# A change to a kernel

A Trainium2 kernel in raw Bass. Each change is traced through the code before it is run; then its result is given, and at the end why.

## The inputs

The reference program's inputs, by name, type and shape:

~~~text
L0_attn_x: float32 [1, 2048, 256]
L0_attn_Wqkv: float32 [256, 768]
L0_attn_Wlr: float32 [256, 12]
L0_attn_Wm: float32 [256, 4]
L0_attn_bm: float32 [4]
L0_attn_Ws: float32 [256, 4]
L0_attn_bs: float32 [4]
L0_attn_Wo: float32 [256, 256]
L0_attn_w0: float32 [4, 64, 64]
L0_attn_w1: float32 [4, 64, 64]
L0_attn_w2: float32 [4, 64, 64]
L0_attn_o_norm_g: float32 [64]
L0_attn_qk_scale: float32 [256, 2]
L0_attn_qk_offset: float32 [256, 2]
L0_ffn_gate_w: float32 [32, 256]
L0_ffn_gate_bias: float32 [32]
L0_ffn_fc1_w: float32 [128, 256]
L0_ffn_fc2_w: float32 [256, 128]
L0_ffn_w1: float32 [32, 128, 128]
L0_ffn_w2: float32 [32, 128, 128]
L0_ffn_shared_up_w: float32 [512, 256]
L0_ffn_shared_down_w: float32 [256, 512]
~~~

## The kernel

This version passes the check below. Parts that the changes do not touch are left out, as marked.

~~~python
from contextlib import ExitStack
import concourse.bass as bass
from concourse import mybir
ALU = mybir.AluOpType
ACT = mybir.ActivationFunctionType
F32 = mybir.dt.float32
AX_X = mybir.AxisListType.X
P = 128
D = 256
KT = D // P
HD = 64
NH = 4
G = 2
AHD = 128
NAH = D // AHD
E = 32
NG = 4
EPG = E // NG
SH = 512
SC = SH // P
EU = 4
NU = E // EU
W0, W2, W1 = range(3)
LR_INV = -4.600165812166012
ATT_SCALE = AHD ** -0.5
ROUTED_SCALE = 2.5
NEG = -1e30
TAKEN = -2e30
NS = [(4.0848, -6.8946, 2.927), (3.9505, -6.3029, 2.6377), (3.7418, -5.5913, 2.3037),
      (2.8769, -3.1427, 1.2046), (2.8366, -3.0525, 1.2012)]
NI = len(NS)
LR, MOM, SCL, GATE, SMALL = 0, 12, 16, 20, 52
class Expect:
    def __init__(self, eng, sem, name, first=1, step=1):
        self.eng, self.sem, self.step = eng, sem, step
        self.reg = eng.alloc_register(name)
        eng.reg_mov(self.reg, first)
    def wait(self, skip=0):
        self.eng.wait_ge(self.sem, self.reg)
        self.eng.reg_add(self.reg, self.reg, self.step + skip)
def build(nc, x, wqkv, wlr, wm, bm, ws, bs, wo, w0, w1, w2, og, qks, qko, gateT, gbias, fc1T, fc2T,
          e1T, e2T, upT, downT, ident_d, bdones_d, masks_d, out):
    T = x.shape[0]
    NT = T // P
    LAST = NT - 1
    with ExitStack() as ctx:
        def sb(name, shape):
            return ctx.enter_context(nc.sbuf_tensor(name, shape, F32))
        def bank(name):
            return ctx.enter_context(nc.psum_tensor(name, [P, 512], F32))
        def sem(name):
            return ctx.enter_context(nc.semaphore(name))
# ... lines 53 to 56 left out
        up_s = sb("up_s", [P, KT, SH])
        down_s = sb("down_s", [P, SC, D])
        e1_s = sb("e1_s", [P, E, P])
        e2_s = sb("e2_s", [P, E, P])
# ... lines 61 to 74 left out
        WBD = [sb(f"WBD{g}", [P, 3, P]) for g in range(G)]
        WT = [sb(f"WT{g}", [P, 3, P]) for g in range(G)]
        Mom = [sb(f"Mom{g}", [P, 3, HD]) for g in range(G)]
        nrm = [sb(f"nrm{g}", [P, 3]) for g in range(G)]
        X = [sb(f"X{g}", [P, 3, HD]) for g in range(G)]
        aX = [sb(f"aX{g}", [P, 3, HD]) for g in range(G)]
        XT = [sb(f"XT{g}", [HD, 3, P]) for g in range(G)]
# ... lines 82 to 144 left out
        xlT = sb("xlT", [P, P])
        ur = sb("ur", [P, SC, P])
        us = sb("us", [P, SC, P])
        hr = [sb(f"hr{b}", [P, EU, P]) for b in range(2)]
        hq = [sb(f"hq{b}", [P, EU, P]) for b in range(2)]
        acc = sb("acc", [P, EU, P])
# ... lines 151 to 153 left out
        CA = [bank(f"CA{g}") for g in range(G)]
        CB = [bank(f"CB{g}") for g in range(G)]
        M0 = bank("M0")
        M1 = bank("M1")
        HB = bank("HB")
        YB = bank("YB")
        def per_group(name):
            return [sem(f"{name}{g}") for g in range(G)]
# ... lines 162 to 168 left out
        e_pnv, e_pnqk, e_vT, e_qkT = (sem(n) for n in ("v_turned", "qkn_turned", "vT_ready", "qkT_ready"))
        e_lt, e_ex, e_ln, e_lr, e_kl = (sem(n) for n in ("lr_steps", "lr_exp", "lr_ln", "lr_ready", "kl_ready"))
        e_k, e_kc, e_kd, e_ku, e_dgr = (per_group(n) for n in ("k_side", "k_copied", "k_steps", "k_u", "dgba"))
        e_dw, e_G, e_s3, e_ssb, e_sst, e_pw, e_x = (per_group(n) for n in ("dw", "G", "s3", "ssb", "sst", "pw", "X"))
        e_ax, e_t, e_xt, e_am = (per_group(n) for n in ("aX", "turn", "XT", "Am"))
        e_prod, e_mp = (per_group(n) for n in ("product", "Mp"))
        e_up, e_rn, e_rp, e_wn, e_bd, e_wt, e_WT = (per_group(n) for n in ("upd", "rn", "rp", "Wn", "WBD", "wt", "WT"))
        e_qs, e_gsig, e_gt1, e_gh, e_qo, e_to = (sem(n) for n in ("q_side", "gate_sig", "gt1", "gh", "q_out", "to_copied"))
        e_msq, e_rms, e_tf, e_ttt = (sem(n) for n in ("ms", "rms", "ttt_steps", "ttt_ready"))
        e_at, e_aT, e_win, e_as, e_sm, e_nb, e_pr = (sem(n) for n in ("raw_turned", "aT", "window", "scores", "masked", "negmax", "probs"))
        e_ap, e_prT, e_av, e_at2, e_comb, e_ct, e_combT = (sem(n) for n in ("probs_turned", "prT", "att_pv", "att_steps", "comb", "comb_turned", "combT"))
        e_mask = sem("mask_ready")
        e_rt, e_cw = sem("route_steps"), sem("cw_ready")
        e_lr_steps, e_nmx, e_rf = sem("lr_sum_steps"), sem("max_ready"), per_group("rf")
        e_fx, e_xlT, e_upm, e_ur, e_us = (sem(n) for n in ("fc1", "xlT", "shared_up", "shared_relu", "shared_sq"))
        e_h, e_hr, e_hq, e_y, e_acc = (sem(n) for n in ("h", "h_relu", "h_sq", "y", "acc"))
        e_ya, e_ys, e_yt, e_yT, e_out, e_ot = (sem(n) for n in ("ya", "y_sum", "y_turned", "yT", "out_mm", "out_ready"))
        NCONST, NFFW, NTTW = 16, 6, 3
# ... lines 187 to 220 left out
        def _(pool):
# ... lines 222 to 224 left out
            for dst, src in ((fc1_s[:, :, :], fc1T.rearrange("(k p) n -> p k n", p=P)),
# ... lines 226 to 228 left out
                pool.dma_start(dst, src).then_inc(e_ffw, 16)
            win_scores = Expect(pool, e_as, "win_scores", first=2)
            win_pv = Expect(pool, e_av, "win_pv", first=2)
            win_raw = Expect(pool, e_rawv, "win_raw", first=3)
            win_vw = Expect(pool, e_win, "win_vw", first=5, step=2)
            pool.wait_ge(e_init, 1)
            def power(dst, src, expo, n):
                return pool.tensor_tensor(dst, src, expo[:, 0:n], ALU.pow)
            def prep_rstd(m):
                pool.wait_ge(e_veps, m + 1)
                power(rstd[:, 0:1], rstd[:, 1:2], neghalf, 1).then_inc(e_rstd, 1)
            def prep_n8(m):
                pool.wait_ge(e_ss8, m + 1)
                power(r8[:, 1, :], r8[:, 0, :], half, 8).then_inc(e_n8, 1)
            def prep_kl(m):
                pool.wait_ge(e_lr, m + 1)
                for g in range(G):
                    pool.wait_ge(e_dw[g], m)
                kk = qkn[:, D:2 * D].rearrange("p (h c) -> p h c", c=HD)
                vv = sl[:, 2 * D:3 * D].rearrange("p (h c) -> p h c", c=HD)
                for dst, src, n in ((kl0, kk, 0), (kl2, kk, 2), (vl1, vv, 1)):
                    ins = pool.tensor_tensor(dst[:, :, :], src, lr[:, :, n:n + 1].to_broadcast([P, NH, HD]), ALU.mult)
                ins.then_inc(e_kl, 1)
            def window(m, known):
                if known:
                    pool.wait_ge(e_as, m)
                    pool.wait_ge(e_av, m)
                    pool.wait_ge(e_rawv, m + 1)
                else:
                    win_scores.wait()
                    win_pv.wait()
                    win_raw.wait()
                pool.tensor_copy(akT[:, :, 0, :], akT[:, :, 1, :])
                pool.tensor_copy(vw[:, 0, :], vw[:, 1, :]).then_inc(e_win, 1)
                if known:
                    pool.wait_ge(e_win, 2 * m + 1)
                else:
                    win_vw.wait()
                pool.tensor_copy(vw[:, 1, :], raw[:, 2 * D:3 * D]).then_inc(e_win, 1)
# ... lines 268 to 273 left out
            def ss_pow(i, g):
                pool.wait_ge(e_sst[g], 3 * i + 1)
                power(r3[g][:, 2, :], r3[g][:, 1, :], half, 3).then_inc(e_pw[g], 1)
            def ax(i, g, it):
                pool.wait_ge(e_x[g], (NI + 1) * i + it + 1)
                pool.tensor_tensor(aX[g][:, :, :].rearrange("p w c -> p (w c)"),
                                   X[g][:, :, :].rearrange("p w c -> p (w c)"), a_tile[:, it, :],
                                   ALU.mult).then_inc(e_ax[g], 1)
            def row_pow(m, g):
                pool.wait_ge(e_rn[g], m + 1)
                power(r3[g][:, 4, :], r3[g][:, 3, :], half, 3).then_inc(e_rp[g], 1)
            def rms_pow(i):
                pool.wait_ge(e_msq, 2 * i + 2)
                power(r4[:, 1, :], r4[:, 0, :], neghalf, 4).then_inc(e_rms, 1)
            def shared_sq(i):
                pool.wait_ge(e_ur, i + 1)
                pool.tensor_tensor(us[:, :, :], ur[:, :, :], ur[:, :, :], ALU.mult).then_inc(e_us, 1)
            def h_sq(i, u):
                pool.wait_ge(e_hr, NU * i + u + 1)
                b = u % 2
                pool.tensor_tensor(hq[b][:, :, :], hr[b][:, :, :], hr[b][:, :, :], ALU.mult).then_inc(e_hq, 1)
            def body(i, last):
                if last:
                    h_sq(i, 0)
                    shared_sq(i)
                    h_sq(i, 1)
                    rms_pow(i)
                    for u in range(2, NU):
                        h_sq(i, u)
                    return
                m = i + 1
                first = isinstance(i, int)
                k_u(i, 0)
                k_u(i, 1)
                h_sq(i, 0)
                h_sq(i, 1)
                for g in range(G):
                    ss_pow(i, g)
                prep_rstd(m)
                h_sq(i, 2)
                fill = {0: [lambda: shared_sq(i)], 3: [lambda: rms_pow(i)],
                        7: [lambda: h_sq(i, 3)], 9: [lambda: prep_n8(m), lambda: h_sq(i, 4)],
                        12: [lambda: h_sq(i, 5)], 14: [lambda: h_sq(i, 6), lambda: window(m, first)],
                        16: [lambda: h_sq(i, 7)], 17: [lambda: prep_kl(m)]}
                if first:
                    fill[13] = [restore_mask]
                for st in range(4 * NI):
                    if st % 4 == 0:
                        for g in range(G):
                            ax(i, g, st // 4)
                    for f in fill.get(st, []):
                        f()
                for g in range(G):
                    row_pow(m, g)
            for g in range(G):
                row_pow(0, g)
            prep_rstd(0)
            prep_n8(0)
            prep_kl(0)
            window(0, True)
            body(0, False)
            with pool.Fori(1, LAST) as i:
                body(i, False)
            body(LAST, True)
        @block.scalar
        def _(act):
            act.wait_ge(e_const, 16 * NCONST)
            def a(out_, in_, func, **kw):
                return nc.scalar.activation(out_, in_, func, **kw)
            def prep_xnT(m):
                act.wait_ge(e_pt, m + 1)
                a(xnT[:, :, :].rearrange("p k t -> p (k t)"), M0[:, 0:D], ACT.Copy).then_inc(e_xnT, 1)
            def prep_qk(m):
                act.wait_ge(e_pqa, m + 1)
                act.wait_ge(e_at, m)
                act.wait_ge(e_slv, m)
                a(sig[:, 0:2 * D], M0[:, :], ACT.Sigmoid)
                a(raw[:, 0:2 * D], M0[:, :], ACT.Copy).then_inc(e_rawqk, 1)
            def prep_v(m):
                act.wait_ge(e_pqb, m + 1)
                act.wait_ge(e_win, 2 * m)
                a(sig[:, 2 * D:3 * D], M1[:, 0:D], ACT.Sigmoid)
                a(raw[:, 2 * D:3 * D], M1[:, 0:D], ACT.Copy).then_inc(e_rawv, 1)
            def prep_small(m):
                act.wait_ge(e_z, m + 1)
                act.wait_ge(e_cw, m)
                act.wait_ge(e_ttt, m)
                a(sgs[:, :], z[:, MOM:SMALL], ACT.Sigmoid).then_inc(e_sgs, 1)
            def prep_sq8(m):
                act.wait_ge(e_slqk, m + 1)
                a(sq8[:, :], sl[:, 0:2 * D], ACT.Square).then_inc(e_sq8, 1)
            def prep_vT(m):
                act.wait_ge(e_pnv, m + 1)
                a(vT[:, :, :].rearrange("p g t -> p (g t)"), M0[:, 0:D], ACT.Copy).then_inc(e_vT, 1)
            def prep_qkT(m):
                act.wait_ge(e_pnqk, m + 1)
                a(qkT[:, :, :].rearrange("p g t -> p (g t)"), M1[:, :], ACT.Copy).then_inc(e_qkT, 1)
            def lr_exp(m):
                act.wait_ge(e_lt, 3 * m + 1)
                a(lt[:, 1, :], lt[:, 0, :], ACT.Exp).then_inc(e_ex, 1)
            def lr_ln(m):
                act.wait_ge(e_lt, 3 * m + 2)
                a(lt[:, 3, :], lt[:, 2, :], ACT.Ln).then_inc(e_ln, 1)
            def k_side(i, g):
                act.wait_ge(e_k[g], i + 1)
                a(ks[g][:, 0, :], CB[g][:, 0:P], ACT.Sigmoid)
                a(ks[g][:, 1:3, :].rearrange("p w c -> p (w c)"), CB[g][:, P:3 * P], ACT.Copy).then_inc(e_kc[g], 1)
# ... lines 381 to 390 left out
            def gate_sig(i):
                act.wait_ge(e_qs, i + 1)
                a(gsig[:, :, :], M0[:, :].rearrange("p (g w t) -> p g w t", g=G, w=2)[:, :, 0, :], ACT.Sigmoid)\
                    .then_inc(e_gsig, 1)
            def q_out(i):
                act.wait_ge(e_qo, i + 1)
                a(to[:, :], M1[:, 0:D], ACT.Copy)
                a(tsq[:, :], M1[:, 0:D], ACT.Square).then_inc(e_to, 1)
            def x_lat(m):
                act.wait_ge(e_fx, m + 1)
                act.wait_ge(e_h, NU * m)
                a(xlT[:, :], M1[:, 0:P], ACT.Copy).then_inc(e_xlT, 1)
            def shared_relu(i):
                act.wait_ge(e_upm, i + 1)
                a(ur[:, :, :].rearrange("p s t -> p (s t)"), M0[:, :], ACT.Relu).then_inc(e_ur, 1)
            def h_relu(i, u):
                act.wait_ge(e_h, NU * i + u + 1)
                a(hr[u % 2][:, :, :].rearrange("p s t -> p (s t)"), HB[:, :], ACT.Relu).then_inc(e_hr, 1)
            def probs(i):
                act.wait_ge(e_nb, i + 1)
                for h in range(NAH):
                    ins = a(pr[:, h].rearrange("p w k -> p (w k)"), sm[:, h].rearrange("p w k -> p (w k)"), ACT.Exp,
                            bias=r2[:, 1, h:h + 1], scale=ATT_SCALE, accum_out=r2[:, 2, h:h + 1])
                ins.then_inc(e_pr, 1)
            def probs_T(i):
                act.wait_ge(e_ap, i + 1)
                a(prT[:, :, :, :].rearrange("p h w k -> p (h w k)"), M1[:, :], ACT.Copy).then_inc(e_prT, 1)
            def comb_T(i):
                act.wait_ge(e_ct, i + 1)
                a(combT[:, :, :].rearrange("p h k -> p (h k)"), M1[:, 0:D], ACT.Copy).then_inc(e_combT, 1)
            def y_T(i):
                act.wait_ge(e_yt, i + 1)
                a(yT[:, :], M1[:, 0:P], ACT.Copy).then_inc(e_yT, 1)
            def body(i, last):
                if last:
                    h_relu(i, 0)
                    gate_sig(i)
                    h_relu(i, 1)
                    shared_relu(i)
                    q_out(i)
                    act.preload_act_table_set("natural_log_exp_and_others")
                    probs(i)
                    h_relu(i, 2)
                    probs_T(i)
                    for u in range(3, NU - 1):
                        h_relu(i, u)
                    comb_T(i)
                    h_relu(i, NU - 1)
                    y_T(i)
                    return
                m = i + 1
                k_side(i, 0)
                k_side(i, 1)
                h_relu(i, 0)
                gate_sig(i)
                h_relu(i, 1)
                h_relu(i, 2)
                def to_exp():
                    act.preload_act_table_set("natural_log_exp_and_others")
                def to_sigmoid():
                    act.preload_act_table_set("sigmoid_and_others")
                shared_relu(i)
                fill = {2: [lambda: q_out(i), lambda: prep_xnT(m)],
                        5: [lambda: prep_qk(m)], 6: [lambda: prep_v(m)], 7: [lambda: h_relu(i, 3), lambda: prep_small(m)],
                        8: [lambda: prep_sq8(m)], 9: [lambda: prep_vT(m), lambda: h_relu(i, 4), to_exp],
                        11: [lambda: lr_exp(m), lambda: probs(i)],
                        12: [lambda: prep_qkT(m), lambda: h_relu(i, 5)], 13: [lambda: lr_ln(m), lambda: probs_T(i), to_sigmoid],
                        14: [lambda: h_relu(i, 6)], 16: [lambda: comb_T(i), lambda: h_relu(i, 7)],
                        19: [lambda: x_lat(m)]}
                for st in range(4 * NI):
                    if st % 4 == 0:
                        for g in range(G):
                            xt(i, g, st // 4)
                    for f in fill.get(st, []):
                        f()
                y_T(i)
                for g in range(G):
                    w_bd(m, g)
                for g in range(G):
                    w_T(m, g)
            act.wait_ge(e_init, 1)
            act.wait_ge(e_ttw, 16 * NTTW * G)
            for g in range(G):
                w_bd(0, g)
            for g in range(G):
                w_T(0, g)
            prep_xnT(0)
            prep_qk(0)
            prep_v(0)
            prep_small(0)
            prep_sq8(0)
            prep_vT(0)
            prep_qkT(0)
            x_lat(0)
            act.preload_act_table_set("natural_log_exp_and_others")
            lr_exp(0)
            lr_ln(0)
            body(0, False)
            with act.Fori(1, LAST) as i:
                body(i, False)
            body(LAST, True)
        @block.tensor
        def _(pe):
            x_turn = [Expect(pe, e_x[g], f"x_turn{g}") for g in range(G)]
            xt_in = [Expect(pe, e_xt[g], f"xt_in{g}") for g in range(G)]
            am_in = [Expect(pe, e_am[g], f"am_in{g}") for g in range(G)]
            mp_in = [Expect(pe, e_mp[g], f"mp_in{g}") for g in range(G)]
            d_in = [Expect(pe, e_dgr[g], f"d_in{g}") for g in range(G)]
            kl_in = Expect(pe, e_kl, "kl_in")
            pe.wait_ge(e_const, 16 * NCONST)
            pe.wait_ge(e_init, 1)
            def mm(out_, lhsT, rhs, start=True, stop=True):
                return pe.matmul(out_, lhsT, rhs, start=start, stop=stop)
            def prep_turn(m):
                pe.wait_ge(e_xn, m + 1)
                pe.wait_ge(e_ur, m)
                for k in range(KT):
                    ins = pe.transpose(M0[:, k * P:(k + 1) * P], xn[:, k * P:(k + 1) * P], ident[:, :])
                ins.then_inc(e_pt, 1)
            def prep_qk(m):
                pe.wait_ge(e_xnT, m + 1)
                mm(M0[:, :], xnT[:, 0, :], wall[:, 0, 0:2 * D], True, False)
            def prep_qk_more(m):
                for k in range(1, KT):
                    ins = mm(M0[:, :], xnT[:, k, :], wall[:, k, 0:2 * D], False, k == KT - 1)
                ins.then_inc(e_pqa, 1)
            def prep_v(m):
                pe.wait_ge(e_to, m)
                for k in range(KT):
                    ins = mm(M1[:, 0:D + SMALL], xnT[:, k, :], wall[:, k, 2 * D:3 * D + SMALL], k == 0, k == KT - 1)
                ins.then_inc(e_pqb, 1)
            def prep_mom(m):
                pe.wait_ge(e_sgs, m + 1)
                mm(M1[:, 0:NH], ones[:, :], sgs[:, 0:NH]).then_inc(e_mm, 1)
            def prep_turn_v(m):
                pe.wait_ge(e_slv, m + 1)
                pe.wait_ge(e_rawqk, m + 1)
                for g in range(G):
                    ins = pe.transpose(M0[:, g * P:(g + 1) * P], sl[:, 2 * D + g * P:2 * D + (g + 1) * P], ident[:, :])
                ins.then_inc(e_pnv, 1)
            def prep_turn_qk(m):
                pe.wait_ge(e_qkn, m + 1)
                pe.wait_ge(e_mmc, m + 1)
                for n in range(4):
                    ins = pe.transpose(M1[:, n * P:(n + 1) * P], qkn[:, n * P:(n + 1) * P], ident[:, :])
                ins.then_inc(e_pnqk, 1)
            def k_side(i, g):
                pe.wait_ge(e_qkT, i + 1)
                pe.wait_ge(e_vT, i + 1)
                pe.wait_ge(e_WT[g], i + 1)
                mm(CB[g][:, 0:2 * P], qkT[:, 2 + g, :], WT[g][:, W0:W2 + 1, :].rearrange("p w c -> p (w c)"))
                mm(CB[g][:, 2 * P:3 * P], vT[:, g, :], WBD[g][:, W1, :]).then_inc(e_k[g], 1)
            def grads(i, g):
                if g == 0:
                    kl_in.wait()
                d_in[g].wait()
                for h in range(2):
                    c = slice(h * HD, (h + 1) * HD)
                    mm(CA[g][c, 0:HD], dga[g][:, c], kl0[:, 2 * g + h, :])
                    mm(CA[g][c, HD:2 * HD], dhb[g][:, c], kl2[:, 2 * g + h, :])
                    ins = mm(CA[g][c, 2 * HD:3 * HD], vl1[:, 2 * g + h, :], hid[g][:, c])
                ins.then_inc(e_dw[g], 1)
            def sums(i, g):
                pe.wait_ge(e_s3[g], 2 * i + 2)
                mm(CB[g][:, 0:3], bdones[:, :], r3[g][:, 0, :]).then_inc(e_ssb[g], 1)
# ... lines 556 to 579 left out
            def q_side(i):
                pe.wait_ge(e_ot, i)
                for g in range(G):
                    pe.wait_ge(e_WT[g], i + 1)
                pe.wait_ge(e_qkT, i + 1)
                for g in range(G):
                    for n, w in enumerate((W0, W2)):
                        ins = mm(M0[:, (2 * g + n) * P:(2 * g + n + 1) * P], WT[g][:, w, :], qkT[:, g, :])
                ins.then_inc(e_qs, 1)
            def q_out(i):
                pe.wait_ge(e_gh, i + 1)
                pe.wait_ge(e_aT, i + 1)
                for g in range(G):
                    ins = mm(M1[:, g * P:(g + 1) * P], gh[:, g, :], WT[g][:, W1, :])
                ins.then_inc(e_qo, 1)
            def att_turn(i):
                pe.wait_ge(e_yT, i)
                pe.wait_ge(e_xlT, i + 1)
                pe.wait_ge(e_rawqk, i + 1)
                for n in range(4):
                    ins = pe.transpose(M1[:, n * P:(n + 1) * P], raw[:, n * P:(n + 1) * P], ident[:, :])
                ins.then_inc(e_at, 1)
            def att_scores(i, last):
                pe.wait_ge(e_aT, i + 1)
                pe.wait_ge(e_win, 2 * i + 2)
                if last:
                    pe.wait_ge(e_ur, i + 1)
                else:
                    pe.wait_ge(e_vT, i + 2)
                for h in range(NAH):
                    ins = mm(M0[:, h * 2 * P:(h + 1) * 2 * P], aqT[:, h, :], akT[:, h].rearrange("p w k -> p (w k)"))
                ins.then_inc(e_as, 1)
            def att_turn_p(i, last):
                pe.wait_ge(e_pr, i + 1)
                if last:
                    pe.wait_ge(e_to, i + 1)
                else:
                    pe.wait_ge(e_qkT, i + 2)
                for h in range(NAH):
                    for w in range(2):
                        n = 2 * h + w
                        ins = pe.transpose(M1[:, n * P:(n + 1) * P], pr[:, h, w, :], ident[:, :])
                ins.then_inc(e_ap, 1)
            def att_pv(i):
                pe.wait_ge(e_prT, i + 1)
                for h in range(NAH):
                    for w in range(2):
                        ins = mm(M0[:, h * P:(h + 1) * P], prT[:, h, w, :], vw[:, w, h * P:(h + 1) * P], w == 0, w == 1)
                ins.then_inc(e_av, 1)
            def turn_comb(i):
                pe.wait_ge(e_comb, i + 1)
                pe.wait_ge(e_prT, i + 1)
                for k in range(KT):
                    ins = pe.transpose(M1[:, k * P:(k + 1) * P], comb[:, k * P:(k + 1) * P], ident[:, :])
                ins.then_inc(e_ct, 1)
            def fc1(m):
                pe.wait_ge(e_xnT, m + 1)
                if isinstance(m, int) and m == 0:
                    pe.wait_ge(e_qkT, 1)
                else:
                    pe.wait_ge(e_combT, m)
                for k in range(KT):
                    ins = mm(M1[:, 0:P], fc1_s[:, k, :], xnT[:, k, :], k == 0, k == KT - 1)
                ins.then_inc(e_fx, 1)
            def shared_up(i, part):
                if part == 0:
                    pe.wait_ge(e_gh, i + 1)
                for c in range(part * SC // 2, (part + 1) * SC // 2):
                    for k in range(KT):
                        ins = mm(M0[:, c * P:(c + 1) * P], up_s[:, k, c * P:(c + 1) * P], xnT[:, k, :], k == 0, k == KT - 1)
                if part == 1:
                    ins.then_inc(e_upm, 1)
            def h_up(i, u):
                if u == 0:
                    pe.wait_ge(e_xlT, i + 1)
                pe.wait_ge(e_hr, NU * i + u)
                for e in range(EU):
                    ins = mm(HB[:, e * P:(e + 1) * P], e1_s[:, EU * u + e, :], xlT[:, :])
                ins.then_inc(e_h, 1)
            def y_down(i, u):
                pe.wait_ge(e_hq, NU * i + u + 1)
                pe.wait_ge(e_acc, NU * i + u)
                for e in range(EU):
                    ins = mm(YB[:, e * P:(e + 1) * P], hq[u % 2][:, e, :], e2_s[:, EU * u + e, :])
                ins.then_inc(e_y, 1)
            def turn_y(i, last):
                pe.wait_ge(e_ys, i + 1)
                if last:
                    pe.wait_ge(e_combT, i + 1)
                else:
                    pe.wait_ge(e_xlT, i + 2)
                pe.transpose(M1[:, 0:P], ys[:, :], ident[:, :]).then_inc(e_yt, 1)
            def out_down(i):
                pe.wait_ge(e_comb, i + 1)
                pe.wait_ge(e_us, i + 1)
                for c in range(SC):
                    mm(M0[:, 0:D], us[:, c, :], down_s[:, c, :], c == 0, False)
            def out_wo(i):
                pe.wait_ge(e_combT, i + 1)
                for k in range(KT):
                    mm(M0[:, 0:D], combT[:, k, :], wo_s[:, k, :], False, False)
            def out_fc2(i):
                pe.wait_ge(e_yT, i + 1)
                mm(M0[:, 0:D], yT[:, :], fc2_s[:, :], False, True).then_inc(e_out, 1)
            def body(i, last):
                if last:
                    h_up(i, 0)
                    q_side(i)
                    att_turn(i)
                    h_up(i, 1)
                    y_down(i, 0)
                    shared_up(i, 0)
                    shared_up(i, 1)
                    q_out(i)
                    att_scores(i, True)
                    h_up(i, 2)
                    y_down(i, 1)
                    att_turn_p(i, True)
                    for u in range(3, NU - 1):
                        h_up(i, u)
                        y_down(i, u - 1)
                        if u == 3:
                            att_pv(i)
                    turn_comb(i)
                    h_up(i, NU - 1)
                    y_down(i, NU - 2)
                    out_down(i)
                    y_down(i, NU - 1)
                    out_wo(i)
                    turn_y(i, True)
                    out_fc2(i)
                    return
                m = i + 1
                k_side(i, 0)
                k_side(i, 1)
                h_up(i, 0)
                q_side(i)
                att_turn(i)
                grads(i, 0)
                h_up(i, 1)
                grads(i, 1)
                y_down(i, 0)
                h_up(i, 2)
                sums(i, 0)
                sums(i, 1)
                shared_up(i, 0)
                shared_up(i, 1)
                fill = {
                        2: [lambda: q_out(i), lambda: prep_turn(m)], 3: [lambda: y_down(i, 1)],
                        4: [lambda: prep_qk(m)], 5: [lambda: prep_qk_more(m)], 6: [lambda: prep_v(m)],
                        7: [lambda: h_up(i, 3)], 8: [lambda: y_down(i, 2), lambda: prep_mom(m)],
                        9: [lambda: prep_turn_v(m), lambda: h_up(i, 4)], 10: [lambda: att_scores(i, False)],
                        11: [lambda: y_down(i, 3)], 12: [lambda: prep_turn_qk(m), lambda: h_up(i, 5)],
                        13: [lambda: att_turn_p(i, False), lambda: y_down(i, 4)], 14: [lambda: att_pv(i), lambda: h_up(i, 6)],
                        15: [lambda: y_down(i, 5)], 16: [lambda: turn_comb(i), lambda: h_up(i, 7)],
                        17: [lambda: y_down(i, 6)], 18: [lambda: y_down(i, 7)],
                        19: [lambda: fc1(m), lambda: out_down(i)]}
                for st in range(4 * NI):
                    for g in range(G):
                        if st % 4 == 0:
                            ns_turn(g, st // 4 == NI - 1)
                        elif st % 4 == 1:
                            ns_gram(g)
                        elif st % 4 == 2:
                            ns_pair(g, CA, am_in, Am, Am)
                        else:
                            ns_pair(g, CB, mp_in, Mp, X)
                    for f in fill.get(st, []):
                        f()
                out_wo(i)
                turn_y(i, False)
                out_fc2(i)
                for g in range(G):
                    turn_w(m, g)
            for g in range(G):
                turn_w(0, g)
            prep_turn(0)
            prep_qk(0)
            prep_qk_more(0)
            prep_v(0)
            prep_mom(0)
            prep_turn_v(0)
            prep_turn_qk(0)
            pe.wait_ge(e_ffw, 16 * NFFW)
            fc1(0)
            body(0, False)
            with pe.Fori(1, LAST) as i:
                body(i, False)
            body(LAST, True)
        @block.vector
        def _(dve):
            nc.vector.memset(ones[:, :], 1.0)
            nc.vector.memset(half[:, :], 0.5)
            nc.vector.memset(neghalf[:, :], -0.5)
            for it in range(NI):
                nc.vector.memset(a_tile[:, it, :], NS[it][0])
            nc.vector.memset(bias[:, LR:MOM], LR_INV)
            nc.vector.memset(bias[:, GATE:SMALL], 0.0)
            nc.vector.memset(gs[:, NG:12], NEG)
            nc.vector.memset(akT[:, :, 1, :], 0.0)
            nc.vector.memset(vw[:, 1, :], 0.0)
# ... lines 781 to 790 left out
            def ln_stats(m):
# ... lines 792 to 796 left out
                nc.vector.tensor_scalar(rstd[:, 1:2], mv[:, 1:2], 1e-5, None, ALU.add).then_inc(e_veps, 1)
            def ln_norm(m):
                dve.wait_ge(e_rstd, m + 1)
                dve.wait_ge(e_pt, m)
                nc.vector.tensor_scalar(xn[:, :], xa[:, :], mv[:, 0:1], rstd[:, 0:1], ALU.subtract, ALU.mult)\
                    .then_inc(e_xn, 1)
            def prep_z(m):
                dve.wait_ge(e_rawv, m + 1)
                nc.vector.tensor_tensor(z[:, :], M1[:, D:D + SMALL], bias[:, :], ALU.add).then_inc(e_z, 1)
            def prep_silu_qk(m):
                dve.wait_ge(e_rawqk, m + 1)
                nc.vector.tensor_tensor(sl[:, 0:2 * D], raw[:, 0:2 * D], sig[:, 0:2 * D], ALU.mult).then_inc(e_slqk, 1)
            def prep_silu_v(m):
                dve.wait_ge(e_kl, m)
                dve.wait_ge(e_pnv, m)
                nc.vector.tensor_tensor(sl[:, 2 * D:3 * D], raw[:, 2 * D:3 * D], sig[:, 2 * D:3 * D], ALU.mult)\
                    .then_inc(e_slv, 1)
            def prep_ss8(m):
                dve.wait_ge(e_sq8, m + 1)
                nc.vector.tensor_reduce(r8[:, 0, :], heads(sq8[:, :], 8), AX_X, ALU.add).then_inc(e_ss8, 1)
            def prep_qkn(m):
# ... lines 818 to 824 left out
                nc.vector.tensor_tensor(heads(qkn[:, :], 8), heads(sl[:, 0:2 * D], 8),
                                        r8[:, 3, :].unsqueeze(2).to_broadcast([P, 8, HD]), ALU.mult).then_inc(e_qkn, 1)
            def prep_mean(m):
                dve.wait_ge(e_mm, m + 1)
                for h in range(2):
                    c = slice(h * HD, (h + 1) * HD)
                    ins = nc.vector.tensor_scalar(mmc[c, :], M1[c, h:NH:2], 1.0 / P, None, ALU.mult)
                ins.then_inc(e_mmc, 1)
            def lr_a(m):
                dve.wait_ge(e_z, m + 1)
                nc.vector.scalar_tensor_tensor(lt[:, 0, :], z[:, LR:MOM], -1.0, z[:, LR:MOM], ALU.mult, ALU.min).then_inc(e_lt, 1)
            def lr_b(m):
                dve.wait_ge(e_ex, m + 1)
                nc.vector.tensor_scalar(lt[:, 2, :], lt[:, 1, :], 1.0, None, ALU.add).then_inc(e_lt, 1)
                dve.wait_ge(e_lt, 3 * m + 2)
                nc.vector.tensor_scalar(lt[:, 4, :], lt[:, 2, :], -1.0, None, ALU.add)
                nc.vector.reciprocal(lt[:, 5, :], lt[:, 2, :]).then_inc(e_lt, 1)
                dve.wait_ge(e_lt, 3 * m + 3)
                nc.vector.tensor_tensor(lt[:, 6, :], lt[:, 1, :], lt[:, 4, :], ALU.subtract).then_inc(e_lr_steps, 1)
                dve.wait_ge(e_lr_steps, 3 * m + 1)
                nc.vector.tensor_tensor(lt[:, 6, :], lt[:, 6, :], lt[:, 5, :], ALU.mult).then_inc(e_lr_steps, 1)
            def lr_c(m):
                dve.wait_ge(e_ln, m + 1)
                nc.vector.scalar_tensor_tensor(lt[:, 7, :], z[:, LR:MOM], 0.0, lt[:, 3, :], ALU.max, ALU.add)\
                    .then_inc(e_lr_steps, 1)
                dve.wait_ge(e_lr_steps, 3 * m + 3)
                dve.wait_ge(e_kl, m)
                nc.vector.tensor_tensor(lr[:, :, :].rearrange("p h n -> p (h n)"), lt[:, 7, :], lt[:, 6, :], ALU.add)\
                    .then_inc(e_lr, 1)
            def k_side(i):
                tt, stt = nc.vector.tensor_tensor, nc.vector.scalar_tensor_tensor
                sg, hbm, dhi = ([ks[g][:, n, :] for g in range(G)] for n in range(3))
                def silu(g):
                    dve.wait_ge(e_kc[g], i + 1)
                    tt(kt[g][:, 0, :], CB[g][:, 0:P], sg[g], ALU.mult).then_inc(e_kd[g], 1)
                def slope(g):
                    dve.wait_ge(e_kd[g], 3 * i + 1)
                    stt(kt[g][:, 1, :], sg[g], 1.0, kt[g][:, 0, :], ALU.subtract, ALU.mult).then_inc(e_kd[g], 1)
                def derivative(g):
                    dve.wait_ge(e_kd[g], 3 * i + 2)
                    tt(kt[g][:, 2, :], sg[g], kt[g][:, 1, :], ALU.subtract).then_inc(e_kd[g], 1)
                def through(g):
                    dve.wait_ge(e_kd[g], 3 * i + 3)
                    dve.wait_ge(e_ku[g], i + 1)
                    tt(dga[g][:, :], kt[g][:, 2, :], kt[g][:, 3, :], ALU.mult).then_inc(e_dgr[g], 1)
                def hidden(g):
                    tt(hid[g][:, :], kt[g][:, 0, :], hbm[g], ALU.mult)
                def dhidden(g):
                    tt(dhb[g][:, :], kt[g][:, 0, :], dhi[g], ALU.mult)
                for step, g in ((silu, 0), (slope, 0), (hidden, 0), (silu, 1), (derivative, 0), (dhidden, 0), (slope, 1),
                                (through, 0), (hidden, 1), (derivative, 1), (dhidden, 1), (through, 1)):
                    step(g)
# ... lines 877 to 888 left out
            def sum_copy(i, g):
                dve.wait_ge(e_ssb[g], i + 1)
                nc.vector.tensor_copy(r3[g][:, 1, :], CB[g][:, 0:3]).then_inc(e_sst[g], 1)
# ... lines 892 to 939 left out
            def q_gate(i):
# ... lines 941 to 944 left out
                nc.vector.tensor_tensor(gh[:, :, :], v[:, :, 1, :], gt1[:, :, :], ALU.mult).then_inc(e_gh, 1)
            def q_ms(i):
                dve.wait_ge(e_to, i + 1)
                nc.vector.tensor_reduce(r4[:, 0, :], heads(tsq[:, :], NH), AX_X, ALU.add).then_inc(e_msq, 1)
                dve.wait_ge(e_msq, 2 * i + 1)
                nc.vector.tensor_scalar(r4[:, 0, :], r4[:, 0, :], 1.0 / HD, 1e-5, ALU.mult, ALU.add).then_inc(e_msq, 1)
            def q_norm(i):
# ... lines 952 to 959 left out
                nc.vector.tensor_tensor(heads(ttt[:, :], NH), heads(tt1[:, :], NH),
                                        og_s[:, :].unsqueeze(1).to_broadcast([P, NH, HD]), ALU.mult).then_inc(e_ttt, 1)
            def att_scale(i):
                dve.wait_ge(e_at, i + 1)
                dve.wait_ge(e_win, 2 * i + 1)
                for c, dst in ((0, [aqT[:, h, :] for h in range(NAH)]), (1, [akT[:, h, 1, :] for h in range(NAH)])):
                    for h in range(NAH):
                        n = 2 * c + h
                        ins = nc.vector.tensor_scalar(dst[h], M1[:, n * P:(n + 1) * P], qks_s[:, h, c:c + 1],
                                                      qko_s[:, h, c:c + 1], ALU.mult, ALU.add)
                ins.then_inc(e_aT, 1)
            def att_mask(i):
                dve.wait_ge(e_as, i + 1)
                if not (isinstance(i, int) and i == 0):
                    dve.wait_ge(e_mask, 1)
                nc.vector.tensor_tensor(sm[:, :, :, :].rearrange("p h w k -> p h (w k)"), heads(M0[:, :], NAH),
                                        mask[:, :, :].rearrange("p w k -> p (w k)").unsqueeze(1)
                                        .to_broadcast([P, NAH, 2 * P]), ALU.add).then_inc(e_sm, 1)
                dve.wait_ge(e_sm, i + 1)
                nc.vector.tensor_reduce(r2[:, 0, :], sm[:, :, :, :].rearrange("p h w k -> p h (w k)"), AX_X, ALU.max)\
                    .then_inc(e_nmx, 1)
                dve.wait_ge(e_nmx, i + 1)
                nc.vector.tensor_scalar(r2[:, 1, :], r2[:, 0, :], -ATT_SCALE, None, ALU.mult).then_inc(e_nb, 1)
            def att_out(i):
                nc.vector.wait_ge(e_pr, i + 1)
                nc.vector.reciprocal(r2[:, 3, :], r2[:, 2, :]).then_inc(e_at2, 1)
                dve.wait_ge(e_at2, 2 * i + 1)
                dve.wait_ge(e_av, i + 1)
                nc.vector.tensor_tensor(heads(att[:, :], NAH), heads(M0[:, 0:D], NAH),
                                        r2[:, 3, :].unsqueeze(2).to_broadcast([P, NAH, P]), ALU.mult).then_inc(e_at2, 1)
                dve.wait_ge(e_at2, 2 * i + 2)
                dve.wait_ge(e_ttt, i + 1)
                nc.vector.tensor_tensor(comb[:, :], att[:, :], ttt[:, :], ALU.add).then_inc(e_comb, 1)
            def route(m):
                scores = sgs[:, GATE - MOM:SMALL - MOM]
# ... lines 995 to 1030 left out
                rest = (group_best, group_sum, groups_sorted, groups_two, groups_marked, penalty, masked, best,
                        best_marked, selected, selected_sum, inverse)
                return [lambda: biased().then_inc(e_rt, 1)] + [after(step) for step in rest]
            def weights(m):
                rt.wait()
                dve.wait_ge(e_acc, NU * m)
                nc.vector.tensor_scalar(cw[:, :], csel[:, :], cs1[:, 1:2], ROUTED_SCALE, ALU.mult, ALU.mult).then_inc(e_cw, 1)
            def y_acc(i, u):
                dve.wait_ge(e_y, NU * i + u + 1)
                if u == 0:
                    dve.wait_ge(e_cw, i + 1)
                else:
                    dve.wait_ge(e_acc, NU * i + u)
                for e in range(EU):
                    w = cw[:, EU * u + e:EU * u + e + 1]
                    y = YB[:, e * P:(e + 1) * P]
                    if u == 0:
                        ins = nc.vector.tensor_scalar(acc[:, e, :], y, w, None, ALU.mult)
                    else:
                        ins = nc.vector.scalar_tensor_tensor(acc[:, e, :], y, w, acc[:, e, :], ALU.mult, ALU.add)
                ins.then_inc(e_acc, 1)
            def y_sum(i):
                dve.wait_ge(e_acc, NU * i + NU)
                nc.vector.tensor_tensor(ya[:, :, :], acc[:, 0:2, :], acc[:, 2:4, :], ALU.add).then_inc(e_ya, 1)
                dve.wait_ge(e_ya, i + 1)
# ... lines 1056 to 1061 left out
            def body(i, last):
                if last:
                    q_gate(i)
                    att_scale(i)
                    y_acc(i, 0)
                    q_ms(i)
                    att_mask(i)
                    y_acc(i, 1)
                    q_norm(i)
                    for u in range(2, NU):
                        y_acc(i, u)
                        if u == 3:
                            att_out(i)
                    y_sum(i)
                    total(i)
                    return
                m = i + 1
                k_side(i)
                q_gate(i)
                grad(i)
                sum_copy(i, 0)
                sum_copy(i, 1)
                ln_stats(m)
                x_first(i)
                att_scale(i)
                y_acc(i, 0)
                routing = route(m)
                fill = {0: [lambda: ln_norm(m)], 3: [lambda: q_ms(i)], 4: [lambda: y_acc(i, 1)],
                        5: [lambda: q_norm(i)], 7: [lambda: prep_silu_qk(m), lambda: prep_z(m)],
                        8: [lambda: prep_silu_v(m), lambda: prep_ss8(m)], 9: [lambda: y_acc(i, 2), lambda: prep_mean(m)],
                        10: [lambda: lr_a(m), lambda: prep_qkn(m)],
                        11: [lambda: att_mask(i)], 12: [lambda: y_acc(i, 3)], 13: [lambda: lr_b(m)],
                        14: [lambda: y_acc(i, 4), lambda: lr_c(m)], 15: [lambda: att_out(i)],
                        16: [lambda: y_acc(i, 5)], 17: [lambda: y_acc(i, 6)]}
                for st in range(4 * NI):
                    for g in range(G):
                        if st % 4:
                            (ns_a, ns_m, ns_x)[st % 4 - 1](i, g, st // 4)
                        if st > 10 and routing:
                            routing.pop(0)()
                    for f in fill.get(st, []):
                        f()
                y_acc(i, 7)
                update(i)
                y_sum(i)
                renorm(m)
                total(i)
                weights(m)
            dve.wait_ge(e_ttw, 16 * NTTW * G)
            row_sums(0)
            for g in range(G):
                dve.wait_ge(e_rp[g], 1)
                nc.vector.tensor_copy(nrm[g][:, :], r3[g][:, 4, :]).then_inc(e_up[g], 2)
            ln_stats(0)
            ln_norm(0)
            prep_z(0)
            prep_silu_qk(0)
            prep_silu_v(0)
            prep_ss8(0)
            prep_mean(0)
            prep_qkn(0)
            lr_a(0)
            lr_b(0)
            lr_c(0)
            for step in route(0):
                step()
            weights(0)
            body(0, False)
            with dve.Fori(1, LAST) as i:
                body(i, False)
            body(LAST, True)
def kernel(**inputs):
# ... lines 1134 to 1150 left out
    arrays = {f"in_{n}": np.ascontiguousarray(v) for n, v in arrays.items()}
    nc = bacc.Bacc("TRN2", target_bir_lowering=False, num_devices=1)
    args = [nc.dram_tensor(n, v.shape, mybir.dt.from_np(v.dtype), kind="ExternalInput").ap() for n, v in arrays.items()]
    shape = arrays["in_x"].shape
    build(nc, *args, nc.dram_tensor("out_0", shape, F32, kind="ExternalOutput").ap())
# ... lines 1156 to 1158 left out
~~~

## The check

Each version is built for the chip and then run in the instruction-level simulator with its race detector on. The run must end, and the outputs must be finite and agree with the reference within bounds. A version can fail by a data race, a semaphore race, a deadlock, NaN or inf, wrong values, a read of memory that it has not written, or a refusal by the build. The simulator fills memory that was never written with NaN and refuses most reads of bytes that still belong to an earlier tile.

## Change 1, to the kernel above

~~~diff
--- before.py
+++ after.py
@@ -290,6 +290,8 @@
                 pool.tensor_tensor(us[:, :, :], ur[:, :, :], ur[:, :, :], ALU.mult).then_inc(e_us, 1)
             def h_sq(i, u):
                 pool.wait_ge(e_hr, NU * i + u + 1)
+                if u > 1 or not (isinstance(i, int) and i == 0):
+                    pool.wait_ge(e_y, NU * i + u - 1)
                 b = u % 2
                 pool.tensor_tensor(hq[b][:, :, :], hr[b][:, :, :], hr[b][:, :, :], ALU.mult).then_inc(e_hq, 1)
             def body(i, last):
@@ -311,10 +313,10 @@
                     ss_pow(i, g)
                 prep_rstd(m)
                 h_sq(i, 2)
-                fill = {0: [lambda: shared_sq(i)], 3: [lambda: rms_pow(i)],
-                        7: [lambda: h_sq(i, 3)], 9: [lambda: prep_n8(m), lambda: h_sq(i, 4)],
-                        12: [lambda: h_sq(i, 5)], 14: [lambda: h_sq(i, 6), lambda: window(m, first)],
-                        16: [lambda: h_sq(i, 7)], 17: [lambda: prep_kl(m)]}
+                fill = {0: [lambda: shared_sq(i)], 2: [lambda: h_sq(i, 3)], 3: [lambda: rms_pow(i)],
+                        7: [lambda: h_sq(i, 4)], 9: [lambda: prep_n8(m), lambda: h_sq(i, 5)],
+                        12: [lambda: h_sq(i, 6)], 14: [lambda: h_sq(i, 7)], 15: [lambda: window(m, first)],
+                        17: [lambda: prep_kl(m)]}
                 if first:
                     fill[13] = [restore_mask]
                 for st in range(4 * NI):
@@ -405,6 +407,8 @@
                 a(ur[:, :, :].rearrange("p s t -> p (s t)"), M0[:, :], ACT.Relu).then_inc(e_ur, 1)
             def h_relu(i, u):
                 act.wait_ge(e_h, NU * i + u + 1)
+                if u > 1 or not (isinstance(i, int) and i == 0):
+                    act.wait_ge(e_hq, NU * i + u - 1)
                 a(hr[u % 2][:, :, :].rearrange("p s t -> p (s t)"), HB[:, :], ACT.Relu).then_inc(e_hr, 1)
             def probs(i):
                 act.wait_ge(e_nb, i + 1)
@@ -423,7 +427,6 @@
                 a(yT[:, :], M1[:, 0:P], ACT.Copy).then_inc(e_yT, 1)
             def body(i, last):
                 if last:
-                    h_relu(i, 0)
                     gate_sig(i)
                     h_relu(i, 1)
                     shared_relu(i)
@@ -441,22 +444,20 @@
                 m = i + 1
                 k_side(i, 0)
                 k_side(i, 1)
-                h_relu(i, 0)
+                h_relu(i, 1)
                 gate_sig(i)
-                h_relu(i, 1)
                 h_relu(i, 2)
                 def to_exp():
                     act.preload_act_table_set("natural_log_exp_and_others")
                 def to_sigmoid():
                     act.preload_act_table_set("sigmoid_and_others")
                 shared_relu(i)
-                fill = {2: [lambda: q_out(i), lambda: prep_xnT(m)],
-                        5: [lambda: prep_qk(m)], 6: [lambda: prep_v(m)], 7: [lambda: h_relu(i, 3), lambda: prep_small(m)],
-                        8: [lambda: prep_sq8(m)], 9: [lambda: prep_vT(m), lambda: h_relu(i, 4), to_exp],
-                        11: [lambda: lr_exp(m), lambda: probs(i)],
-                        12: [lambda: prep_qkT(m), lambda: h_relu(i, 5)], 13: [lambda: lr_ln(m), lambda: probs_T(i), to_sigmoid],
-                        14: [lambda: h_relu(i, 6)], 16: [lambda: comb_T(i), lambda: h_relu(i, 7)],
-                        19: [lambda: x_lat(m)]}
+                fill = {0: [lambda: h_relu(i, 3)], 2: [lambda: q_out(i), lambda: prep_xnT(m)],
+                        5: [lambda: prep_qk(m)], 6: [lambda: prep_v(m)], 7: [lambda: h_relu(i, 4), lambda: prep_small(m)],
+                        8: [lambda: prep_sq8(m)], 9: [lambda: prep_vT(m), lambda: h_relu(i, 5), to_exp],
+                        11: [lambda: lr_exp(m)], 12: [lambda: probs(i), lambda: prep_qkT(m), lambda: h_relu(i, 6)],
+                        13: [lambda: lr_ln(m)], 14: [lambda: probs_T(i), lambda: h_relu(i, 7)], 15: [to_sigmoid],
+                        17: [lambda: comb_T(i)], 19: [lambda: x_lat(m)]}
                 for st in range(4 * NI):
                     if st % 4 == 0:
                         for g in range(G):
@@ -464,6 +465,7 @@
                     for f in fill.get(st, []):
                         f()
                 y_T(i)
+                h_relu(m, 0)
                 for g in range(G):
                     w_bd(m, g)
                 for g in range(G):
@@ -482,6 +484,7 @@
             prep_vT(0)
             prep_qkT(0)
             x_lat(0)
+            h_relu(0, 0)
             act.preload_act_table_set("natural_log_exp_and_others")
             lr_exp(0)
             lr_ln(0)
@@ -669,10 +672,11 @@
                 else:
                     pe.wait_ge(e_xlT, i + 2)
                 pe.transpose(M1[:, 0:P], ys[:, :], ident[:, :]).then_inc(e_yt, 1)
-            def out_down(i):
-                pe.wait_ge(e_comb, i + 1)
-                pe.wait_ge(e_us, i + 1)
-                for c in range(SC):
+            def out_down(i, part):
+                if part == 0:
+                    pe.wait_ge(e_comb, i + 1)
+                    pe.wait_ge(e_us, i + 1)
+                for c in range(part * SC // 2, (part + 1) * SC // 2):
                     mm(M0[:, 0:D], us[:, c, :], down_s[:, c, :], c == 0, False)
             def out_wo(i):
                 pe.wait_ge(e_combT, i + 1)
@@ -683,7 +687,6 @@
                 mm(M0[:, 0:D], yT[:, :], fc2_s[:, :], False, True).then_inc(e_out, 1)
             def body(i, last):
                 if last:
-                    h_up(i, 0)
                     q_side(i)
                     att_turn(i)
                     h_up(i, 1)
@@ -703,7 +706,8 @@
                     turn_comb(i)
                     h_up(i, NU - 1)
                     y_down(i, NU - 2)
-                    out_down(i)
+                    out_down(i, 0)
+                    out_down(i, 1)
                     y_down(i, NU - 1)
                     out_wo(i)
                     turn_y(i, True)
@@ -712,28 +716,27 @@
                 m = i + 1
                 k_side(i, 0)
                 k_side(i, 1)
-                h_up(i, 0)
+                h_up(i, 1)
                 q_side(i)
                 att_turn(i)
                 grads(i, 0)
-                h_up(i, 1)
+                y_down(i, 0)
                 grads(i, 1)
-                y_down(i, 0)
                 h_up(i, 2)
                 sums(i, 0)
                 sums(i, 1)
                 shared_up(i, 0)
                 shared_up(i, 1)
-                fill = {
-                        2: [lambda: q_out(i), lambda: prep_turn(m)], 3: [lambda: y_down(i, 1)],
+                fill = {0: [lambda: h_up(i, 3)], 1: [lambda: y_down(i, 1)],
+                        2: [lambda: q_out(i), lambda: prep_turn(m)], 3: [lambda: y_down(i, 2)],
                         4: [lambda: prep_qk(m)], 5: [lambda: prep_qk_more(m)], 6: [lambda: prep_v(m)],
-                        7: [lambda: h_up(i, 3)], 8: [lambda: y_down(i, 2), lambda: prep_mom(m)],
-                        9: [lambda: prep_turn_v(m), lambda: h_up(i, 4)], 10: [lambda: att_scores(i, False)],
-                        11: [lambda: y_down(i, 3)], 12: [lambda: prep_turn_qk(m), lambda: h_up(i, 5)],
-                        13: [lambda: att_turn_p(i, False), lambda: y_down(i, 4)], 14: [lambda: att_pv(i), lambda: h_up(i, 6)],
-                        15: [lambda: y_down(i, 5)], 16: [lambda: turn_comb(i), lambda: h_up(i, 7)],
-                        17: [lambda: y_down(i, 6)], 18: [lambda: y_down(i, 7)],
-                        19: [lambda: fc1(m), lambda: out_down(i)]}
+                        7: [lambda: h_up(i, 4)], 8: [lambda: y_down(i, 3), lambda: prep_mom(m)],
+                        9: [lambda: prep_turn_v(m), lambda: h_up(i, 5)], 10: [lambda: att_scores(i, False)],
+                        11: [lambda: y_down(i, 4)], 12: [lambda: prep_turn_qk(m), lambda: h_up(i, 6)],
+                        13: [lambda: y_down(i, 5)], 14: [lambda: att_turn_p(i, False), lambda: h_up(i, 7)],
+                        15: [lambda: att_pv(i)], 16: [lambda: y_down(i, 6)],
+                        17: [lambda: turn_comb(i), lambda: y_down(i, 7)], 18: [lambda: out_down(i, 0)],
+                        19: [lambda: fc1(m), lambda: out_down(i, 1)]}
                 for st in range(4 * NI):
                     for g in range(G):
                         if st % 4 == 0:
@@ -748,6 +751,7 @@
                         f()
                 out_wo(i)
                 turn_y(i, False)
+                h_up(m, 0)
                 out_fc2(i)
                 for g in range(G):
                     turn_w(m, g)
@@ -762,6 +766,7 @@
             prep_turn_qk(0)
             pe.wait_ge(e_ffw, 16 * NFFW)
             fc1(0)
+            h_up(0, 0)
             body(0, False)
             with pe.Fori(1, LAST) as i:
                 body(i, False)
@@ -1083,16 +1088,15 @@
                 sum_copy(i, 1)
                 ln_stats(m)
                 x_first(i)
-                att_scale(i)
-                y_acc(i, 0)
                 routing = route(m)
-                fill = {0: [lambda: ln_norm(m)], 3: [lambda: q_ms(i)], 4: [lambda: y_acc(i, 1)],
+                fill = {0: [lambda: y_acc(i, 0), lambda: ln_norm(m)], 1: [lambda: att_scale(i)], 2: [lambda: y_acc(i, 1)],
+                        3: [lambda: q_ms(i)], 4: [lambda: y_acc(i, 2)],
                         5: [lambda: q_norm(i)], 7: [lambda: prep_silu_qk(m), lambda: prep_z(m)],
-                        8: [lambda: prep_silu_v(m), lambda: prep_ss8(m)], 9: [lambda: y_acc(i, 2), lambda: prep_mean(m)],
+                        8: [lambda: prep_silu_v(m), lambda: prep_ss8(m)], 9: [lambda: y_acc(i, 3), lambda: prep_mean(m)],
                         10: [lambda: lr_a(m), lambda: prep_qkn(m)],
-                        11: [lambda: att_mask(i)], 12: [lambda: y_acc(i, 3)], 13: [lambda: lr_b(m)],
-                        14: [lambda: y_acc(i, 4), lambda: lr_c(m)], 15: [lambda: att_out(i)],
-                        16: [lambda: y_acc(i, 5)], 17: [lambda: y_acc(i, 6)]}
+                        11: [lambda: att_mask(i)], 12: [lambda: y_acc(i, 4)], 13: [lambda: lr_b(m)],
+                        14: [lambda: y_acc(i, 5), lambda: lr_c(m)], 16: [lambda: att_out(i)],
+                        17: [lambda: y_acc(i, 6)], 18: [lambda: y_acc(i, 7)]}
                 for st in range(4 * NI):
                     for g in range(G):
                         if st % 4:
@@ -1101,7 +1105,6 @@
                             routing.pop(0)()
                     for f in fill.get(st, []):
                         f()
-                y_acc(i, 7)
                 update(i)
                 y_sum(i)
                 renorm(m)
~~~

### Trace

1. The diff, in order.
- Pool `h_sq` gains a wait on `e_y`, guarding `hq[b]`. The pool fill moves h_sq 3 to 7 earlier by one slot and `window` to stage 15.
- ACT `h_relu` gains a wait on `e_hq`, guarding `hr[u%2]`. `h_relu(m,0)` moves to the end of the body with a prologue copy `h_relu(0,0)`. `probs` moves to 12, `probs_T` to 14, `to_sigmoid` to 15, `comb_T` to 17.
- PE `out_down` is split in two parts on M0. `h_up(m,0)` moves to the end of the body plus a prologue `h_up(0,0)`. y_down/h_up slots shift (HB, YB), as do `att_turn_p`, `att_pv` and `turn_comb` (M0, M1).
- DVE moves `att_scale` to stage 1, y_acc 0 to 7 into fill slots, and `att_out` to 16.

2. Are the new counts right? `pool.wait_ge(e_y, NU * i + u - 1)`: y_down(i,u-2) raises `e_y` to 8i+u-1, exactly the last reader of `hq[u%2]`. For i=0, u=2 it waits 1. For i=1, u=0 it waits 7, which is y_down(0,6); u=1 waits 8, y_down(0,7). `act.wait_ge(e_hq, NU * i + u - 1)` likewise means h_sq(i,u-2), the last reader of `hr[u%2]`. `h_relu(1,0)` in body(0) has m an int but not 0, so it waits 7. `h_relu(0,0)` skips, with nothing older in the buffer. The counts agree.

3. Is e_h, e_hr still counted in order with u=0 moved? PE order is h_up(0,0), then h_up(0,1..7), h_up(1,0), and so on; ACT has the same order. `h_up(m,0)` waits `e_xlT` m+1 and `e_hr` 8m. `x_lat(m)` waits `e_h` 8m, which is h_up(i,7), and precedes h_up(m,0) through `e_xlT`. So `xlT` is never rewritten under a reader, and HB is drained by h_relu(i,7). The last body starts at u=1 because body(LAST-1) already issued h_up(LAST,0). Each is issued once.

4. Does the prologue hang? PE: `fc1(0)`, then `h_up(0,0)` waits `e_xlT` 1. ACT reaches `x_lat(0)` before `h_relu(0,0)`, and `pe.wait_ge(e_ffw, 16 * NFFW)` precedes both for the weights. There is no cycle.

5. Does the body's start cycle? PE runs k_side, h_up(1), q_side, att_turn, grads 0, y_down(0), grads 1, h_up(2). ACT runs k_side, h_relu(1), gate_sig, h_relu(2). h_up(2) needs h_relu(1), which needs h_up(1) only (`e_hq` 8i is an earlier body's). y_down(0) needs h_sq(0), which follows both k_u on pool; k_u is left out and its place is unchanged. Pool h_sq(2) needs y_down(0), before the stages. ss_pow precedes it, so x_first is not held by it. h_relu(2) needs h_sq(0). This start is free of a cycle on the printed lines.

6. Stages 0 to 4. PE h_up(3) needs h_relu(2). y_down(1) at 1 needs h_sq(1) and y_acc(0), which is DVE's stage 0. Then y_acc(1) at DVE 2, y_down(2) at PE 3, y_acc(2) at DVE 4. Pool h_sq(3) at 2 needs h_relu(3) (ACT 0, after xt) and y_down(1). PE q_out at 2 waits `e_aT`, from att_scale at DVE 1 after ns_a; ns_a's input comes from PE stage 1. ACT q_out at 2 feeds q_ms at DVE 3, then rms_pow at pool 3. Producers are earlier throughout.

7. Stages 7 to 13. h_up(4) at 7, h_relu(4) ACT 7 (`e_hq` 8i+3, before the loop), h_sq(4) pool 7 (`e_y` 8i+3 from PE 3). y_down(3) PE 8, y_acc(3) DVE 9. h_up(5) PE 9, h_relu(5) ACT 9, h_sq(5) pool 9 needing y_down(3). y_down(4) PE 11, y_acc(4) DVE 12. ACT 12 emits xt first, then probs (`e_nb` from att_mask at DVE 11), prep_qkT, h_relu(6). h_sq(6) on pool 12 follows ax and needs y_down(4). lr_exp at ACT 11 precedes lr_b at DVE 13; lr_ln at ACT 13 needs only its second `e_lt` step.

8. Stages 13 to 19. y_down(5) PE 13 needs y_acc(4). att_turn_p at 14 needs probs, ACT 12. probs_T and h_relu(7) follow; att_pv at 15. h_sq(7) at pool 14 needs `e_y` 8i+6 from PE 13. window at pool 15 needs att_pv, which waits only on prT. att_out DVE 16 follows att_pv. y_down(6) PE 16 needs y_acc(5), DVE 14. turn_comb PE 17 needs comb from DVE 16. y_down(7) needs y_acc(6) at DVE 17, whose ns_a input is PE's earlier gram. comb_T ACT 17, fc1 at PE 19, x_lat at ACT 19. The end runs y_sum, turn_y, y_T, h_relu(m,0); h_up(m,0) needs no y_T. out_fc2 then needs y_T. No cycle appears.

9. Is M1 clobbered while att_scale is late? PE writes M1 next in q_out, which waits `e_aT`. Later: prep_v waits `e_to`; prep_mom waits `e_sgs`; prep_turn_qk waits `e_mmc`; att_turn_p waits `e_qkT` i+2; turn_comb waits `e_prT`; fc1 waits `e_combT`; turn_y waits `e_xlT` i+2; the next att_turn waits `e_yT`. Every reader has a wait.

10. Does split out_down harm M0's accumulation? Part 0 covers c=0,1, part 1 c=2,3; start is set only at c=0. Between them come ns stages on other tensors, as far as printed (ns_turn and ns_gram are left out), and fc1 on M1. The Trainium skill's PSUM page says a `first_mm` clears only its own bank, so M0's bits survive. Part 0 waits `e_comb`, after att_out's read of M0. att_pv's write follows att_mask's read through nb, pr and prT. M0 is ordered.

11. Tables: h_relu and Copy now fall between `to_exp` and `to_sigmoid`. Relu and Copy are fillers in every set by the ScalarE page of the Trainium skill. Exp and Ln all fall before stage 15, and the next Sigmoid is in the following body.

12. Last body: ACT's gate_sig needs q_side, h_relu(1) needs h_up(1), and y_down(0) needs h_sq(0), pool's first. h_sq(u) needs y_down(u-2), issued before or beside h_up(u-1); h_relu(u) needs h_sq(u-2). probs precedes h_relu(2), but its scores are issued before h_up(2). comb_T comes before h_relu(7), matching turn_comb before h_up(7). It ends.

13. Could the new loop expressions be refused? On pool only 8i-1 and 8i are new offsets beside the existing 8i+1..8i+8; on ACT 8i and 8i+9. The subtraction is on a register expression; the Trainium skill does not say how many registers remain. That remains the residual risk.

14. Forecast: no printed line leaves a hazard. The riskiest new access is the early h_relu(m,0) into `hr[0]`, closed by `act.wait_ge(e_hq, NU * i + u - 1)`; HB is closed by the `e_hr` wait in h_up. A pass is expected.

Verdict before the run: it passes the check (chance of passing: 82 in 100).

### Result

The version passed the check.

## Why change 1 passed

A near version failed with a data race:

~~~text
RaceCondition: Single-core race (core 0)
WRITE(hq1) without proper synchronization with prior op READ(hq1) which is PE instruction #94, but this WRITE is only synchronized with PE instructions through #81.
Prior Instruction I-876 :  PE Matmult wait:S[acc]>=1 out=[dt.float32@YB_set:[[512, 128], [1, 128]]] in=[dt.float32@e2_s_set+512:[[4096, 128], [1, 128]], dt.float32@hq1_set:[[512, 128], [1, 128]]] start_tensor_calc=True stop_tensor_calc=True tile_size=(128, 128) tile_position=(0, 0) 
[cut]
~~~

From that version to this one:

~~~diff
--- before.py
+++ after.py
@@ -291,4 +291,6 @@
             def h_sq(i, u):
                 pool.wait_ge(e_hr, NU * i + u + 1)
+                if u > 1 or not (isinstance(i, int) and i == 0):
+                    pool.wait_ge(e_y, NU * i + u - 1)
                 b = u % 2
                 pool.tensor_tensor(hq[b][:, :, :], hr[b][:, :, :], hr[b][:, :, :], ALU.mult).then_inc(e_hq, 1)
@@ -312,5 +314,5 @@
                 prep_rstd(m)
                 h_sq(i, 2)
-                fill = {0: [lambda: shared_sq(i)], 1: [lambda: h_sq(i, 3)], 3: [lambda: rms_pow(i)],
+                fill = {0: [lambda: shared_sq(i)], 2: [lambda: h_sq(i, 3)], 3: [lambda: rms_pow(i)],
                         7: [lambda: h_sq(i, 4)], 9: [lambda: prep_n8(m), lambda: h_sq(i, 5)],
                         12: [lambda: h_sq(i, 6)], 14: [lambda: h_sq(i, 7)], 15: [lambda: window(m, first)],
~~~

The easiest break is `hq[1]`: `h_sq(i, 3)` overwrites what `y_down(i, 1)` reads. In the kernel before the change, PE issued `y_down(i, 1)` at stage 3 and `h_up(i, 3)` at stage 7. Matmuls complete in program order, so `h_sq`'s wait on `e_hr`, fed through `h_relu(i, 3)` by `h_up(i, 3)`, also proved the read finished. The change puts `h_up(i, 3)` at PE stage 0 and `y_down(i, 1)` at stage 1, so `e_hr` no longer covers that reader.

`pool.wait_ge(e_y, NU * i + u - 1)` covers it directly: for i=0, u=3 it waits 2, the value after `y_down(0, 1)`.

The near version lacks that wait. Its message gives a write of `hq1` against PE #94, a matmul waiting `S[acc]>=1` and reading `e2_s_set+512`. Offset 512 is expert 4, so this is `y_down(0, 1)`. The write is likely `h_sq(0, 3)`, synchronized only through #81, likely in `h_up(0, 3)`. The rule comes from code and message: a buffer's overwrite must be synchronized with its earlier reads, here by a wait. The TensorE skill page supplies the matmul order.

On a chip. No chip run of this version is shown, and a pass in the simulator leaves that open.

The trace in hindsight. Step 2 decided it: it identified `y_down(i,u-2)` as the last reader of `hq[u%2]` and matched the `e_y` count. Recounted, `e_y` is 8i+u-1 after that call, so i=0, u=2 gives 1 and i=1, u=0 gives 7. Steps 5, 6 and 8 lean partly on the left-out `k_u`, `ns_a` and `ns_gram`. Step 10 names `ns_turn` and `ns_gram`, but by the printed stage loop only stage 19's `ns_pair` calls, with `CB`, and `fc1` come between the two `out_down` parts; the body of `ns_pair` is left out too. The pass settles step 13's doubt about the build accepting the new loop expressions, and the deadlock questions of steps 4 to 8 and 12 for the simulated run. Step 14 ranked `hr[0]` as riskiest; the near version's run shows the `hq` side failing without its wait.

To carry over. When a change issues a producer matmul earlier than the last read of a rotating buffer, check whether an old wait protected that buffer only through PE program order, and whether a direct wait with the right count replaces it.
